# A change to a kernel

A Trainium2 kernel in raw Bass. Each change is traced through the code before it is run; then its result is given, and at the end why.

## The inputs

From the reference program:

~~~python
kernel_name = 'mk_lm_tower_d1_tok_ids1024_r4_21d450'
~~~

The reference program's inputs, by name, type and shape:

~~~text
x: int32 [32, 256]
L0_tok_codebook: float32 [2048, 256]
L0_tok_W1: float32 [256, 1024]
L0_tok_b1: float32 [1024]
L0_tok_W2: float32 [1024, 256]
L0_tok_b2: float32 [256]
L0_attn_q_w: float32 [1024, 256]
L0_attn_k_w: float32 [256, 256]
L0_attn_v_w: float32 [256, 256]
L0_attn_o_w: float32 [256, 1024]
L0_attn_dw_r: float32 [256, 1, 7]
L0_attn_pw_r: float32 [256, 256]
L0_attn_dw_i: float32 [256, 1, 7]
L0_attn_pw_i: float32 [256, 256]
L0_attn_gate_w: float32 [256, 256]
L0_attn_alpha_raw: float32 [1]
L0_ffn_gate_weight: float32 [64, 256]
L0_ffn_e_bias: float32 [64]
L0_ffn_w1: float32 [64, 128, 256]
L0_ffn_w2: float32 [64, 256, 128]
L0_ffn_w3: float32 [64, 128, 256]
L0_ffn_shared_gate: float32 [256, 256]
L0_ffn_shared_up: float32 [256, 256]
L0_ffn_shared_down: float32 [256, 256]
~~~

## The kernel

This version passes the check below. Parts that the changes do not touch are left out, as marked.

~~~python
from contextlib import ExitStack
import numpy as np
import concourse.bass as bass
from concourse import mybir
F32 = mybir.dt.float32
F16 = mybir.dt.float16
I32 = mybir.dt.int32
ALU = mybir.AluOpType
ACT = mybir.ActivationFunctionType
AX = mybir.AxisListType.X
P = 128
B, N, D = 32, 256, 256
T = B * N
TILES = T // P
DH = D // P
CODES, HID = 2048, 1024
HC = HID // P
CHUNK = 64
BINS = CHUNK // 2 + 1
LOW = 4
HIGH = BINS - LOW
TAPS = 7
PAD = TAPS - 1
# ... lines 24 to 27 left out
E, TOPK, NG, TG, FF, CAP = 64, 8, 8, 4, 128, 256
HALVES = CAP // P
XW = D + E
# ... lines 31 to 34 left out
CREDIT = 2
def finished(eng, sem, step):
    eng.wait_ge(sem, step + (1 + CREDIT))
def pool_finished(pool, k, sem, step):
    finished(pool, sem, step)
    pool.sem_inc(k.pool_waited, 1)
class Kept:
    pass
class Chain:
    def __init__(self, eng, sem):
        self.eng, self.sem, self.n = eng, sem, 0
    def mark(self, ins):
        ins.then_inc(self.sem, 1)
        self.n += 1
        return self.n
    def reach(self, n):
        self.eng.wait_ge(self.sem, n)
    def link(self, ins):
        self.reach(self.mark(ins))
    def restart(self):
        self.reach(self.n)
        self.eng.sem_clear(self.sem)
        self.n = 0
def shape_constants():
# ... lines 59 to 65 left out
    for c in range(2):
        rows = slice(c * CHUNK, (c + 1) * CHUNK)
# ... lines 68 to 74 left out
    rows = 4 * HIGH
# ... lines 76 to 93 left out
    before = (np.arange(NG)[None, :] < np.arange(NG)[:, None]).astype(float)
    tie = np.broadcast_to(np.stack([before, 1 - before]).reshape(1, 2 * NG * NG), (P, 2 * NG * NG))
    slot = np.broadcast_to(np.arange(CAP), (P, CAP))
    cols = np.zeros((P, 8))
# ... lines 98 to 104 left out
def build(nc, d, out, sizes):
    ctx = ExitStack()
    with ctx:
        def sb(name, shape, dt=F32):
            return ctx.enter_context(nc.sbuf_tensor(name, shape, dt))
# ... lines 110 to 112 left out
        k.dve_chain, k.act_chain, k.pool_chain = sem("dve_chain"), sem("act_chain"), sem("pool_chain")
        k.table = nc.dram_tensor("code_table", [CODES, 2 * D], F32)
        k.token_rows = nc.dram_tensor("token_rows", [T, XW], F32)
        k.z = sb("z", [P, TILES * D])
        k.const = sb("const", [P, sizes["c_f32"]])
        k.idft_high = sb("idft_high", [4 * HIGH, 2, 2, P])
        k.c16 = sb("c16", [P, sizes["c_f16"]], F16)
# ... lines 120 to 126 left out
        k.ident = part(P)
        k.tie = part(2 * NG * NG).rearrange("p (a g h) -> p a g h", a=2, g=NG)
        k.cols = part(8)
        k.slot_row, k.ident16, k.tile_col = k.c16[:, 0:CAP], k.c16[:, CAP:CAP + P], k.c16[:, CAP + P:CAP + P + 1]
        k.tri, k.ones = (k.c16[:, CAP + P + 2 + i * P:CAP + P + 2 + (i + 1) * P] for i in range(2))
        k.idx = sb("idx", [P, TILES], I32)
        k.alpha_raw = sb("alpha_raw", [P, 1])
        k.alpha = sb("alpha", [P, 1])
        k.low_T = sb("low_T", [P, DH, TILES * LOWC])
        k.att = sb("att", [P, GROUPS * D])
        k.counts = sb("counts", [P, 1 + E * TILES], F16)
        k.gather_idx = sb("gather_idx", [P, E, HALVES], I32)
        k.scatter_idx = sb("scatter_idx", [P, E, HALVES], I32)
        k.zeros = sb("zeros", [P, HALVES * D])[:, :]
        k.trash_zeroed, k.trash_stored, k.pool_waited = sem("trash_zeroed"), sem("trash_stored"), sem("pool_waited")
        stage_a(nc, d, k)
# ... lines 143 to 150 stand in the diff
    def __enter__(self):
        return self
    def __exit__(self, *a):
        return self.ctx.__exit__(*a)
    def sb(self, name, shape, dt=F32):
        return self.ctx.enter_context(self.nc.sbuf_tensor(f"{self.tag}_{name}", shape, dt))
    def bank(self, name, dt=F32):
        return self.ctx.enter_context(self.nc.psum_tensor(f"{self.tag}_ps_{name}", [P, 512], dt))
    def banks(self, name, n):
        return self.ctx.enter_context(self.nc.psum_tensor(f"{self.tag}_ps_{name}", [P, n, 512], F32))
    def sems(self, names):
        return [self.ctx.enter_context(self.nc.semaphore(f"{self.tag}_{n}")) for n in names.split()]
    def block(self):
        return self.ctx.enter_context(self.nc.Block())
def stage_a(nc, d, k):
    with Stage(nc, "a") as st:
        w_loaded, c_loaded = st.sems("w_loaded c_loaded")
        codes_loaded = st.sems("codes0 codes1 codes2 codes3")
        row_stored = st.sems("row_stored0 row_stored1")
        stages = st.sems("up_done gelu_done down_done row_read var_ready rstd_ready row_ready")
        up_done, gelu_done, down_done, row_read, var_ready, rstd_ready, row_ready = stages
        up = [st.bank(f"up{i}") for i in range(2)]
        down = [st.bank(f"down{i}") for i in range(2)]
# ... lines 174 to 182 left out
        rows = [zpart(2 * D) for _ in range(2)]
        stats = zpart(6)
        mv, veps, rstd = ([zpart(n) for _ in range(2)] for n in (2, 1, 1))
        block = st.block()
        @block.sync
        def _(sp):
            for s in stages:
                sp.sem_inc(s, CREDIT)
            sp.dma_start(w1, d["tok_W1"].rearrange("(c p) n -> p c n", p=P)).then_inc(w_loaded, 16)
            sp.dma_start(b1, d["tok_b1"]).then_inc(w_loaded, 16)
# ... lines 193 to 196 left out
            sp.dma_start(w2, d["tok_W2"].rearrange("(c p) n -> p c n", p=P)).then_inc(w_loaded, 16)
            sp.dma_start(b2, d["tok_b2"].partition_broadcast(P)).then_inc(w_loaded, 16)
# ... lines 199 to 204 left out
            with sp.Fori(0, 4) as g:
                for r in range(4):
                    finished(sp, row_ready, g * 4 + r)
                    sp.dma_start(k.table[bass.ds(g * 512 + r * P, P), :], rows[r % 2]).then_inc(row_stored[r % 2], 16)
# ... lines 209 to 211 left out
        def _(pe):
            pe.wait_ge(w_loaded, 16 * 4)
# ... lines 214 to 231 left out
        def _(act):
            act.wait_ge(w_loaded, 16 * 4)
            with act.Fori(0, 4) as g:
                for h in range(HC):
                    finished(act, up_done, g * HC + h)
                    if h == 0:
                        finished(act, down_done, g * 4 - 1)
                    nc.scalar.activation(hid[:, h, :], up[h % 2][:, :], ACT.Gelu_apprx_tanh,
                                         bias=b1[:, h:h + 1]).then_inc(gelu_done, 1)
            act.wait_ge(c_loaded, 16 * 5)
            nc.scalar.activation(k.alpha[:, 0:1], k.alpha_raw[:, :], ACT.Sigmoid)
        @block.gpsimd
        def _(pool):
            pool.wait_ge(c_loaded, 16 * 5)
            with pool.Fori(0, 8) as i:
                for par in range(2):
                    pool_finished(pool, k, var_ready, 2 * i + par)
                    nc.gpsimd.tensor_tensor(rstd[par], veps[par], k.cols[:, 4:5], ALU.pow).then_inc(rstd_ready, 1)
        @block.vector
        def _(dve):
            ch = Chain(dve, k.dve_chain)
            dve.wait_ge(w_loaded, 16 * 4)
            with dve.Fori(0, 4) as g:
                for r in range(4):
# ... lines 256 to 258 left out
                    nc.vector.tensor_tensor(row[:, D:2 * D], down[r % 2][:, 0:D], b2, ALU.add).then_inc(row_read, 1)
# ... lines 260 to 262 left out
                    nc.vector.tensor_scalar(veps[r % 2], mv[r % 2][:, 1:2], 1e-5, None, ALU.add).then_inc(var_ready, 1)
# ... lines 264 to 266 left out
                    nc.vector.tensor_tensor(row[:, D:2 * D], row[:, 0:D], row[:, D:2 * D], ALU.add).then_inc(row_ready, 1)
                ch.restart()
def stage_b(nc, d, k):
    with Stage(nc, "b") as st:
        w_loaded, pads_zeroed = st.sems("w_loaded pads_zeroed")
        rows_gathered = st.sems("rows_gathered0 rows_gathered1 rows_gathered2 rows_gathered3")
        idx_ready = st.sems("idx_ready")[0]
        stages = st.sems("dft_done gate_mm gate_turned mixed back_mm low_copied high_copied first_tap gate_ready gate_copied "
# ... lines 275 to 280 left out
        rows = [st.sb(f"rows{i}", [P, 2, 2 * D]) for i in range(4)]
# ... lines 282 to 287 left out
        gate = [st.sb(f"gate{i}", [P, 2 * D]) for i in range(4)]
        total = [st.sb(f"total{i}", [P, 2 * D]) for i in range(2)]
        spec_ps = st.banks("spec", 2)
        gate_ps, turn_ps = st.bank("gate"), st.bank("turn")
        mix_ps, back_ps = st.banks("mix", 2), st.banks("back", 2)
        block = st.block()
        BATCHES, PAIRS = B, B // 2
        @block.sync
        def _(sp):
            for s in stages:
                sp.sem_inc(s, CREDIT)
            sp.dma_start(pw[:, :, :, :], d["pw_T"].rearrange("r (c p) n -> p r c n", p=P)).then_inc(w_loaded, 16)
            sp.dma_start(gate_w[:, :, :], d["gate_wT"].rearrange("(c p) n -> p c n", p=P)).then_inc(w_loaded, 16)
            sp.dma_start(dw[:, :, :, :], d["dw"].rearrange("p (r c t) -> p r c t", r=2, c=DH)).then_inc(w_loaded, 16)
        @block.gpsimd
        def _(pool):
            def gather(s, slot):
                nc.gpsimd.tensor_copy(tile_idx[slot][:, :], k.idx[:, bass.ds(s * 2, 2)]).then_inc(idx_ready, 1)
                pool.wait_ge(idx_ready, s + 1)
                pool.sem_inc(k.pool_waited, 1)
                for t in range(2):
                    nc.gpsimd.indirect_dma_start(rows[slot][:, t, :], None, k.table[:, :],
                                                 bass.IndirectOffsetOnAxis(ap=tile_idx[slot][:, t:t + 1], axis=0),
                                                 bounds_check=CODES - 1).then_inc(rows_gathered[slot], 16)
# ... lines 312 to 322 left out
            def step(i, c, more=True):
                s = 4 * i + c
                slot = (c + 2) % 4
# ... lines 326 to 342 left out
        def _(pe):
            def spectrum(i, c):
                s, slot = 4 * i + c, c % 4
# ... lines 346 to 390 left out
            def body(i, j, last=PAIRS):
                pair, s = 2 * i + j, 4 * i + 2 * j
# ... lines 393 to 421 left out
        def _(act):
            def unpack(s, u, pair, pair_par):
# ... lines 424 to 427 left out
                for c in range(DH):
                    ins = nc.scalar.activation(high[pair_par][:, c, :, u, :, PAD:],
# ... lines 430 to 432 left out
            def tap0(s, pair, pair_par):
                finished(act, high_copied, s)
                finished(act, gelu_done, pair - 2)
                for c in range(DH):
                    for r in range(2):
                        last = nc.scalar.activation(conv[pair_par][:, c, r, :, :],
# ... lines 439 to 441 left out
            def gate_fn(s, u):
                finished(act, gate_mm, s)
                finished(act, gate_turned, s - 2)
                nc.scalar.activation(spread[u][:, :, :], gate_ps[:, 0:DH * 4].unsqueeze(2).to_broadcast([P, DH * 4, CHUNK]),
                                     ACT.Tanh, scale=0.5 / CHUNK).then_inc(gate_ready, 1)
# ... lines 447 to 463 left out
            def body(i, j, last=PAIRS):
                pair, s, nxt = 2 * i + j, 4 * i + 2 * j, (2 * j + 2) % 4
                if last > 2:
                    unpack(s + 4, 0, pair + 2, j % 2)
                mix_copy(s, 0)
                if last > 2:
                    unpack(s + 5, 1, pair + 2, j % 2)
                if last > 1:
                    gate_fn(s + 2, 0)
                mix_copy(s + 1, 1)
                if last > 2:
                    tap0(s + 5, pair + 2, j % 2)
                if last > 1:
                    gate_copy(s + 2, nxt)
                    gate_fn(s + 3, 1)
                    gate_copy(s + 3, nxt + 1)
                    gelu(pair + 1, (j + 1) % 2)
# ... lines 481 to 497 left out
        def _(dve):
            ch = Chain(dve, k.dve_chain)
            def convolve(pair, par):
                finished(dve, first_tap, pair)
                done = [0] * 4
# ... lines 503 to 521 left out
            def body(i, j, last=PAIRS):
                pair, s = 2 * i + j, 4 * i + 2 * j
                if last > 1:
                    convolve(pair + 1, (j + 1) % 2)
                for u in range(2):
                    sum_up(s + u, (2 * j + u) % 4)
# ... lines 528 to 541 left out
def stage_c(nc, d, k):
    with Stage(nc, "c") as st:
        w_loaded = st.sems("w_loaded")[0]
        stages = st.sems("rows_ready q_mm kv_mm q_copied kv_copied scores_mm biased max_ready exp_done normed turned "
                         "turned_act turned_dve values_mm values_act values_dve out_mm out_copied low_scaled")
# ... lines 547 to 552 left out
        rows = st.sb("rows", [P, DH, P])
# ... lines 554 to 565 left out
        block = st.block()
        INV = 1.0 / float(np.sqrt(HD))
        @block.sync
        def _(sp):
            for s in stages:
                sp.sem_inc(s, CREDIT)
            for w, name in ((q_w, "q_T"), (k_w, "k_T"), (v_w, "v_T"), (o_w, "o_T")):
                sp.dma_start(w[:, :, :], d[name].rearrange("(c p) n -> p c n", p=P)).then_inc(w_loaded, 16)
        @block.gpsimd
        def _(pool):
            with pool.Fori(0, GROUPS) as g:
                pool_finished(pool, k, kv_mm, g - 1)
                nc.gpsimd.tensor_copy(rows[:, :, :], k.low_T[:, :, bass.ds(g * P, P)]).then_inc(rows_ready, 1)
# ... lines 579 to 636 left out
        def _(act):
            with act.Fori(0, GROUPS) as g:
# ... lines 639 to 645 left out
                for n in range(4):
                    finished(act, max_ready, g * 4 + n)
                    for i in range(4):
                        ins = nc.scalar.activation(prob[:, n, i, :], prob[:, n, i, :], ACT.Exp, scale=INV,
# ... lines 650 to 661 left out
        def _(dve):
# ... lines 663 to 693 left out
def stage_d(nc, d, k, out):
    QT = 4
    STEPS = TILES // QT
    QE = QT * E
    with Stage(nc, "d") as st:
        w_loaded, counts_zeroed = st.sems("w_loaded counts_zeroed")
        rows_stored = st.sems("rows_stored0 rows_stored1")
        out_stored = st.sems("out_stored0 out_stored1")
        stages = st.sems("low_mm h_ready var_ready rstd_ready x_ready turned xT_ready route_mm scores_ready chosen counts_mm "
# ... lines 703 to 707 left out
        down = st.sb("down", [P, DH, D])
# ... lines 709 to 711 left out
        xT = [st.sb(f"xT{i}", [P, DH, QT * P]) for i in range(2)]
# ... lines 713 to 726 left out
        before = st.sb("before", [P, E], F16)
        wsum, winv = st.sb("wsum", [P, QT]), st.sb("winv", [P, QT])
        silu = [st.sb(f"silu{i}", [P, QT * P]) for i in range(2)]
        hidden = [st.sb(f"hidden{i}", [P, QT * P]) for i in range(2)]
        res = [st.sb(f"res{i}", [P, QT, D]) for i in range(2)]
        low_ps, x_ps = st.banks("low", 2), st.banks("x", 2)
        route_ps, count_ps = st.bank("route"), st.bank("count")
        gate_ps, up_ps = st.bank("gate"), st.bank("up")
        block = st.block()
        @block.sync
        def _(sp):
# ... lines 738 to 756 left out
        def _(pool):
            pool.wait_ge(k.trash_zeroed, 1)
            pool.dma_start(out[T:T + CAP, :].rearrange("(t p) n -> p t n", p=P),
                           k.zeros.rearrange("p (t n) -> p t n", t=HALVES)).then_inc(k.trash_stored, 16)
            with pool.Fori(0, STEPS) as s:
                pool_finished(pool, k, var_ready, s)
                nc.gpsimd.tensor_tensor(rstd[:, :], veps[:, :], k.cols[:, 4:5].to_broadcast([P, QT]), ALU.pow
                                        ).then_inc(rstd_ready, 1)
            pool.wait_ge(k.trash_stored, 16)
        @block.tensor
        def _(pe):
            def step(i, par):
# ... lines 769 to 787 left out
                for f in range(2):
# ... lines 789 to 793 left out
                    mm.then_inc(up_mm, 1)
# ... lines 795 to 799 left out
                mm.then_inc(down_mm, 1)
# ... lines 801 to 809 left out
                mm.then_inc(counts_mm, 1)
            pe.wait_ge(w_loaded, 16 * 4)
# ... lines 812 to 816 left out
        def _(act):
            with act.Fori(0, STEPS // 2) as i:
                for par in range(2):
                    s = 2 * i + par
                    finished(act, turned, s)
                    finished(act, down_mm, s - 2)
                    nc.scalar.activation(xT[par][:, :, :].rearrange("p c n -> p (c n)"),
                                         x_ps[:, :, :].rearrange("p c n -> p (c n)"), ACT.Copy).then_inc(xT_ready, 1)
                    finished(act, route_mm, s)
                    finished(act, chosen, s - 1)
                    finished(act, rows_ready, s - 1)
                    nc.scalar.activation(scores[:, :], route_ps[:, 0:QE], ACT.Sigmoid).then_inc(scores_ready, 1)
                    for f in range(2):
                        finished(act, up_mm, s * 2 + f)
                        finished(act, hidden_ready, s * 2 + (f - 2))
                        nc.scalar.activation(silu[f][:, :], gate_ps[:, :], ACT.Sigmoid).then_inc(silu_done, 1)
        @block.vector
        def _(dve):
# ... lines 835 to 837 left out
            def token_norm(s, par):
# ... lines 839 to 843 left out
                nc.vector.tensor_copy(veps[:, :], k.cols[:, 4:5].to_broadcast([P, QT])).then_inc(h_ready, 1)
# ... lines 845 to 852 left out
                nc.vector.tensor_scalar(veps[:, :], mv[:, :, 1], 1e-5, None, ALU.add).then_inc(var_ready, 1)
                finished(dve, rstd_ready, s)
                dve.wait_ge(rows_stored[par], (s - par) * 8)
                for t in range(QT):
                    ins = nc.vector.tensor_scalar(x[par][:, t, 0:D], h[par][:, t, :], mv[:, t, 0:1], rstd[:, t:t + 1],
                                                  ALU.subtract, ALU.mult)
                ins.then_inc(x_ready, 1)
            def choose(s, par):
# ... lines 861 to 874 left out
                for t in range(QT):
                    other = gs[:, t, :].unsqueeze(1).to_broadcast([P, NG, NG])
                    own = gs[:, t, :].unsqueeze(2).to_broadcast([P, NG, NG])
# ... lines 878 to 900 left out
            def weights(s, par):
# ... lines 902 to 907 left out
                nc.vector.scalar_tensor_tensor(out=w, in0=w, scalar=SCALE, in1=winv[:, :].unsqueeze(2).to_broadcast([P, QT, E]),
                                               op0=ALU.mult, op1=ALU.mult).then_inc(rows_ready, 1)
            def shared_expert(s, par):
                for f in range(2):
                    finished(dve, silu_done, s * 2 + f)
                    finished(dve, down_mm, s - 1)
                    ch.link(tt(silu[f][:, :], gate_ps[:, :], silu[f][:, :], ALU.mult))
                    tt(hidden[f][:, :], up_ps[:, :], silu[f][:, :], ALU.mult).then_inc(hidden_ready, 1)
            def count(s):
                finished(dve, counts_mm, s)
                to = k.counts[:, 1:].rearrange("p (e t) -> p t e", e=E)[:, bass.ds(s * QT, QT), :]
                nc.vector.tensor_scalar(to, count_ps[:, 0:QE].rearrange("p (t e) -> p t e", t=QT), COUNT_MAX, None, ALU.min
                                        ).then_inc(counted, 1)
                ch.link(nc.vector.tensor_reduce(sel_sum[:, :], sel[:, :].rearrange("p (t e) -> p e t", t=QT), AX, ALU.add))
                tt(before[:, :], before[:, :], sel_sum[:, :], ALU.add).then_inc(total_ready, 1)
            ch.link(nc.vector.memset(k.zeros, 0.0))
            nc.vector.memset(before[:, :], 0.0).then_inc(counts_zeroed, 1)
            nc.vector.memset(k.counts[:, 0:1], 0.0).then_inc(counts_zeroed, 1)
            nc.vector.memset(l3[:, :], 0.0).then_inc(k.trash_zeroed, 1)
            ch.restart()
            dve.wait_ge(w_loaded, 16 * 4)
            with dve.Fori(0, STEPS // 2) as i:
                for par in range(2):
                    s = 2 * i + par
                    token_norm(s, par)
                    shared_expert(s, par)
                    choose(s, par)
                    weights(s, par)
                    finished(dve, down_mm, s)
                    dve.wait_ge(out_stored[par], i * 16)
                    for b in range(2):
                        ins = tt(res[par][:, 2 * b:2 * b + 2, :].rearrange("p t n -> p (t n)"), x_ps[:, b, :],
                                 h[par][:, 2 * b:2 * b + 2, :].rearrange("p t n -> p (t n)"), ALU.add)
# ... lines 941 to 1192 stand in the diff
       ("q_T", [D, NH * HD], F32), ("k_T", [D, NKV * 2 * HD], F32), ("v_T", [D, NKV * HD], F32), ("o_T", [NH * HD, D], F32),
       ("route_T", [D, E], F32), ("e_bias", [1, E], F32), ("shared_T", [D, 2 * D], F32), ("down_T", [D, D], F32),
       ("experts", [E, P, 3 * D], F32)]
def kernel(x, L0_tok_codebook, L0_tok_W1, L0_tok_b1, L0_tok_W2, L0_tok_b2, L0_attn_q_w, L0_attn_k_w, L0_attn_v_w,
           L0_attn_o_w, L0_attn_dw_r, L0_attn_pw_r, L0_attn_dw_i, L0_attn_pw_i, L0_attn_gate_w, L0_attn_alpha_raw,
           L0_ffn_gate_weight, L0_ffn_e_bias, L0_ffn_w1, L0_ffn_w2, L0_ffn_w3, L0_ffn_shared_gate, L0_ffn_shared_up,
           L0_ffn_shared_down):
    import numpy as _np
    import concourse.bacc as _bacc
    from concourse.bass_utils import run_bass_kernel_spmd as _run
    def c(a):
        return _np.ascontiguousarray(a)
    def a_(a):
        return _np.asarray(a)
    f32, high, f16 = shape_constants()
    dw = _np.stack([a_(L0_attn_dw_r)[:, 0], a_(L0_attn_dw_i)[:, 0]]).reshape(2, DH, P, TAPS).transpose(2, 0, 1, 3)
    k_T = a_(L0_attn_k_w).reshape(NKV, 1, HD, D).repeat(2, 1).reshape(NKV * 2 * HD, D).T
    w1, w3 = (a_(w).transpose(0, 2, 1).reshape(E, DH, P, FF).transpose(0, 2, 1, 3).reshape(E, P, DH * FF)
              for w in (L0_ffn_w1, L0_ffn_w3))
    w2 = a_(L0_ffn_w2).transpose(0, 2, 1)
    arrays = {
        "x": c(a_(x).reshape(TILES, P).T), "codes_T": c(a_(L0_tok_codebook).T), "tok_W1": c(L0_tok_W1),
        "tok_b1": c(a_(L0_tok_b1).reshape(HC, P).T), "tok_W2": c(L0_tok_W2), "tok_b2": c(a_(L0_tok_b2).reshape(1, D)),
        "alpha_raw": c(a_(L0_attn_alpha_raw).reshape(1, 1)),
        "pw_T": c(_np.stack([a_(L0_attn_pw_r).T, a_(L0_attn_pw_i).T])), "gate_wT": c(a_(L0_attn_gate_w).T),
        "dw": c(dw.reshape(P, -1)), "q_T": c(a_(L0_attn_q_w).T), "k_T": c(k_T), "v_T": c(a_(L0_attn_v_w).T),
# ... lines 1219 to 1235 left out
~~~

## The check

Each version is built for the chip and then run in the instruction-level simulator with its race detector on. The run must end, and the outputs must be finite and agree with the reference within bounds. A version can fail by a data race, a semaphore race, a deadlock, NaN or inf, wrong values, a read of memory that it has not written, or a refusal by the build. The simulator fills memory that was never written with NaN and refuses most reads of bytes that still belong to an earlier tile. The race detector takes semaphore waits and drains, with what follows from them, as order. Queue order serves between TensorE's matmuls and transposes, except in the row-tile case below; on another engine it does not order a compute instruction's write after an earlier compute instruction's read, whatever the distance. It also counts as data races, when nothing orders them, two engines on one PSUM bank and 32-partition quadrant, reads included; two matmuls from different row tiles of one tiling mode into one bank and quadrant; and two Pool instructions in which different Q7 cores both read or both write the same 16 partitions, the cores being counted from each operand's start partition. A wait on an engine's compute instruction covers its earlier compute instructions. Most reads of SBUF or PSUM bytes last written under another tensor's name are refused, padding included.

## Change 1, to the kernel above

~~~diff
--- before.py
+++ after.py
@@ -143,8 +143,7 @@
         stage_b(nc, d, k)
         stage_c(nc, d, k)
         stage_d(nc, d, k, out)
-        stage_e(nc, d, k)
-        stage_f(nc, d, k, out)
+        stage_e(nc, d, k, out)
 class Stage:
     def __init__(self, nc, tag):
         self.nc, self.tag, self.ctx = nc, tag, ExitStack()
@@ -941,252 +940,277 @@
                     ins.then_inc(out_ready, 1)
                     count(s)
                 ch.restart()
-def stage_e(nc, d, k):
-    STEPS = E // 2
+def stage_e(nc, d, k, out):
+    PAIRS, LEAD, AHEAD, ROUND = E // 2, 4, 3, 4
+    LOOPS = (PAIRS - LEAD) // 2
     with Stage(nc, "e") as st:
-        stages = st.sems("counts_mm copied bounds_ready tile_found picked compared indices_ready col_ready")
-        counts_mm, copied, bounds_ready, tile_found, picked, compared, indices_ready, col_ready = stages
-        cts = [st.sb(f"cts{i}", [P, P], F16) for i in range(2)]
-        bounds = [st.sb(f"bounds{i}", [P, 2]) for i in range(2)]
-        hot = [st.sb(f"hot{i}", [P, CAP], F16) for i in range(2)]
+        w_loaded = st.sems("w_loaded0 w_loaded1 w_loaded2 w_loaded3")
+        gathered = st.sems("gathered0 gathered1 gathered2 gathered3")
+        added = st.sems("added0 added1")
+        gi_ready, si_ready = st.sems("gi_ready si_ready")
+        stages = st.sems("counts_mm counts_copied bounds_ready tile_found picked compared indices_ready turned xT_ready "
+                         "gate_mm up_mm gate_ready hidden_ready down_mm weights_ready scaled")
+        (counts_mm, counts_copied, bounds_ready, tile_found, picked, compared, indices_ready, turned, xT_ready,
+         gate_mm, up_mm, gate_ready, hidden_ready, down_mm, weights_ready, scaled) = stages
+        cts = st.sb("cts", [P, P], F16)
+        bounds = st.sb("bounds", [P, 2])
+        hot = st.sb("hot", [P, CAP], F16)
         below = st.sb("below", [P, 2, HALVES, P])
         fine = st.sb("fine", [P, 2 * HALVES])
         token = st.sb("token", [P, 2 * HALVES])
         empty = st.sb("empty", [P, 2 * HALVES])
-        col_ps = [st.bank(f"col{i}") for i in range(2)]
-        pick_ps = [st.banks(f"pick{i}", 2) for i in range(2)]
-        block = st.block()
-        @block.sync
-        def _(sp):
-            for s in stages:
-                sp.sem_inc(s, CREDIT)
-        @block.tensor
-        def _(pe):
-            def columns(s, par):
-                finished(pe, copied, s - 2)
-                finished(pe, bounds_ready, s - 2)
-                now = k.counts[:, bass.ds(s * P + 1, P)]
-                last = k.counts[:, bass.ds(s * P, P)]
-                nc.tensor.matmul(col_ps[par][:, 0:P], now, k.ident16, start=True, stop=True)
-                nc.tensor.matmul(col_ps[par][:, P:P + 1], last, k.ident16[:, P - 1:P], start=True, stop=True
-                                 ).then_inc(counts_mm, 1)
-            def pick(s, par):
-                finished(pe, tile_found, s)
-                finished(pe, copied, s)
-                finished(pe, compared, s - 2)
-                for e in range(2):
-                    rows = slice(e * TILES, (e + 1) * TILES)
-                    for hf in range(HALVES):
-                        w = hot[par][rows, hf * P:(hf + 1) * P]
-                        nc.tensor.matmul(pick_ps[par][:, e, hf * P:(hf + 1) * P], w, cts[par][rows, :], start=True, stop=True)
-                        mm = nc.tensor.matmul(pick_ps[par][:, e, CAP + hf:CAP + hf + 1], w, k.tile_col[rows, :],
-                                              start=True, stop=True)
-                mm.then_inc(picked, 1)
-            columns(0, 0)
-            with pe.Fori(0, STEPS // 2 - 1) as i:
-                for par in range(2):
-                    s = 2 * i + par
-                    columns(s + 1, 1 - par)
-                    pick(s, par)
-            columns(STEPS - 1, 1)
-            pick(STEPS - 2, 0)
-            pick(STEPS - 1, 1)
-        @block.scalar
-        def _(act):
-            with act.Fori(0, STEPS // 2) as i:
-                for par in range(2):
-                    s = 2 * i + par
-                    finished(act, counts_mm, s)
-                    finished(act, tile_found, s - 2)
-                    nc.scalar.activation(bounds[par][:, 0:1], col_ps[par][:, P - 1:P], ACT.Copy)
-                    nc.scalar.activation(bounds[par][:, 1:2], col_ps[par][:, P:P + 1], ACT.Copy, scale=k.cols[:, 5:6]
-                                         ).then_inc(bounds_ready, 1)
-                    finished(act, picked, s - 2)
-                    nc.scalar.activation(cts[par][:, :], col_ps[par][:, 0:P], ACT.Copy).then_inc(copied, 1)
-        @block.vector
-        def _(dve):
-            ch = Chain(dve, k.dve_chain)
-            def find_tile(s, par):
-                finished(dve, bounds_ready, s)
-                finished(dve, picked, s - 2)
-                ch.link(nc.vector.tensor_scalar(hot[par][:, :], k.slot_row, bounds[par][:, 1:2], None, ALU.is_ge))
-                nc.vector.scalar_tensor_tensor(out=hot[par][:, :], in0=k.slot_row, scalar=bounds[par][:, 0:1],
-                                               in1=hot[par][:, :], op0=ALU.is_lt, op1=ALU.mult).then_inc(tile_found, 1)
-            def find_token(s, par):
-                finished(dve, picked, s)
-                for hf in range(HALVES):
-                    ch.mark(nc.vector.tensor_scalar(below[:, :, hf, :], pick_ps[par][:, :, hf * P:(hf + 1) * P],
-                                                    k.cols[:, hf:hf + 1], None, ALU.is_le))
-                ch.reach(ch.n)
-                ch.link(nc.vector.tensor_reduce(fine[:, :], below[:, :, :, :].rearrange("p e h n -> p (e h) n"), AX, ALU.add))
-                ch.mark(nc.vector.tensor_scalar(empty[:, :], fine[:, :], P - 0.5, None, ALU.is_ge))
-                nc.vector.scalar_tensor_tensor(out=token[:, :].rearrange("p (e h) -> p e h", e=2),
-                                               in0=pick_ps[par][:, :, CAP:CAP + HALVES], scalar=float(P),
-                                               in1=fine[:, :].rearrange("p (e h) -> p e h", e=2),
-                                               op0=ALU.mult, op1=ALU.add).then_inc(compared, 1)
-                finished(dve, compared, s)
-                ch.reach(ch.n)
-                pair = token[:, :].rearrange("p (e h) -> p e h", e=2)
-                ch.mark(nc.vector.tensor_copy(k.gather_idx[:, bass.ds(2 * s, 2), :], pair))
-                ch.link(nc.vector.tensor_tensor(empty[:, :].rearrange("p (e h) -> p e h", e=2),
-                                                empty[:, :].rearrange("p (e h) -> p e h", e=2),
-                                                k.cols[:, 2:4].unsqueeze(1).to_broadcast([P, 2, HALVES]), ALU.mult))
-                nc.vector.tensor_tensor(k.scatter_idx[:, bass.ds(2 * s, 2), :], pair,
-                                        empty[:, :].rearrange("p (e h) -> p e h", e=2), ALU.add).then_inc(indices_ready, 1)
-            find_tile(0, 0)
-            ch.restart()
-            with dve.Fori(0, STEPS // 2 - 1) as i:
-                for par in range(2):
-                    s = 2 * i + par
-                    find_tile(s + 1, 1 - par)
-                    find_token(s, par)
-                ch.restart()
-            find_tile(STEPS - 1, 1)
-            find_token(STEPS - 2, 0)
-            find_token(STEPS - 1, 1)
-            ch.restart()
-def stage_f(nc, d, k, out):
-    with Stage(nc, "f") as st:
-        w_loaded = st.sems("w_loaded0 w_loaded1")
-        gathered = st.sems("gathered0 gathered1")
-        added = st.sems("added0 added1")
-        gi_ready, si_ready = st.sems("gi_ready si_ready")
-        stages = st.sems("turned xT_ready up_mm gate_ready hidden_ready down_mm weights_ready scaled")
-        turned, xT_ready, up_mm, gate_ready, hidden_ready, down_mm, weights_ready, scaled = stages
-        w = [st.sb(f"w{i}", [P, 3 * D]) for i in range(2)]
-        x = [st.sb(f"x{i}", [P, HALVES, XW]) for i in range(2)]
-        gi = [st.sb(f"gi{i}", [P, HALVES], I32) for i in range(2)]
+        w = [st.sb(f"w{i}", [P, 3 * D]) for i in range(ROUND)]
+        x = [st.sb(f"x{i}", [P, HALVES, XW]) for i in range(ROUND)]
+        gi = [st.sb(f"gi{i}", [P, HALVES], I32) for i in range(ROUND)]
         si = [st.sb(f"si{i}", [P, HALVES], I32) for i in range(2)]
         xT = [st.sb(f"xT{i}", [P, DH, CAP]) for i in range(2)]
         gate = [st.sb(f"gate{i}", [P, CAP]) for i in range(2)]
         hidden = [st.sb(f"hidden{i}", [P, CAP]) for i in range(2)]
         wcol = [st.sb(f"wcol{i}", [P, HALVES]) for i in range(2)]
         y = [st.sb(f"y{i}", [P, HALVES, D]) for i in range(2)]
-        x_ps, up_ps, down_ps = ([st.bank(f"{n}{i}") for i in range(2)] for n in ("x", "up", "down"))
+        x_ps = [st.bank(f"x{i}") for i in range(2)]
+        gate_ps, up_ps, down_ps, col_ps = (st.bank(n) for n in ("gate", "up", "down", "col"))
+        pick_ps = st.banks("pick", 2)
         block = st.block()
+        def seen(s_sems, i, c):
+            return s_sems[c % ROUND], 32 * i + 32 * (c // ROUND + 1)
         @block.sync
         def _(sp):
             for s in stages:
                 sp.sem_inc(s, CREDIT)
-            with sp.Fori(0, E // 2) as i:
-                for par in range(2):
-                    finished(sp, down_mm, 2 * i + (par - 2))
-                    sp.dma_start(w[par][:, :], d["experts"][bass.ds(2 * i + par, 1), :, :].rearrange("a p n -> p (a n)")
-                                 ).then_inc(w_loaded[par], 16)
+            def load(i, c):
+                sp.dma_start(w[c][:, :], d["experts"][bass.ds(ROUND * i + c, 1), :, :].rearrange("a p n -> p (a n)")
+                             ).then_inc(w_loaded[c], 16)
+            for c in range(ROUND):
+                load(0, c)
+            with sp.Fori(1, E // ROUND) as i:
+                for c in range(ROUND):
+                    finished(sp, down_mm, ROUND * i + (c - ROUND))
+                    load(i, c)
         @block.gpsimd
         def _(pool):
-            def gather(s, par):
-                pool_finished(pool, k, weights_ready, s - 2)
-                pool_finished(pool, k, turned, s - 2)
-                nc.gpsimd.tensor_copy(gi[par][:, :], k.gather_idx[:, bass.ds(s, 1), :].rearrange("p a h -> p (a h)")
+            def gather(i, c):
+                s, slot = ROUND * i + c, c % ROUND
+                pool_finished(pool, k, indices_ready, (ROUND // 2) * i + c // 2)
+                if not (isinstance(s, int) and s < ROUND):
+                    pool_finished(pool, k, weights_ready, s - ROUND)
+                    pool_finished(pool, k, turned, s - ROUND)
+                nc.gpsimd.tensor_copy(gi[slot][:, :], k.gather_idx[:, bass.ds(s, 1), :].rearrange("p a h -> p (a h)")
                                       ).then_inc(gi_ready, 1)
                 pool.wait_ge(gi_ready, s + 1)
                 pool.sem_inc(k.pool_waited, 1)
                 for hf in range(HALVES):
-                    nc.gpsimd.indirect_dma_start(x[par][:, hf, :], None, k.token_rows[:, :],
-                                                 bass.IndirectOffsetOnAxis(ap=gi[par][:, hf:hf + 1], axis=0),
-                                                 bounds_check=T - 1).then_inc(gathered[par], 16)
-            def add(s, par, before, own):
+                    nc.gpsimd.indirect_dma_start(x[slot][:, hf, :], None, k.token_rows[:, :],
+                                                 bass.IndirectOffsetOnAxis(ap=gi[slot][:, hf:hf + 1], axis=0),
+                                                 bounds_check=T - 1).then_inc(gathered[slot], 16)
+            def add(i, c):
+                s, par = ROUND * i + c, c % 2
                 nc.gpsimd.tensor_copy(si[par][:, :], k.scatter_idx[:, bass.ds(s, 1), :].rearrange("p a h -> p (a h)")
                                       ).then_inc(si_ready, 1)
                 pool.wait_ge(si_ready, s + 1)
                 pool.sem_inc(k.pool_waited, 1)
                 pool_finished(pool, k, scaled, s)
-                pool.wait_ge(added[1 - par], before)
-                pool.sem_inc(k.pool_waited, 1)
+                if not (isinstance(s, int) and s == 0):
+                    pool.wait_ge(added[1 - par], 64 * i + 32 * ((c + 1) // 2))
+                    pool.sem_inc(k.pool_waited, 1)
                 for hf in range(HALVES):
                     nc.gpsimd.indirect_dma_start(out[:, :], bass.IndirectOffsetOnAxis(ap=si[par][:, hf:hf + 1], axis=0),
                                                  y[par][:, hf, :], None, bounds_check=T + CAP - 1, compute_op=ALU.add
                                                  ).then_inc(added[par], 16)
-            gather(0, 0)
-            gather(1, 1)
-            with pool.Fori(0, E // 2 - 1) as i:
-                add(2 * i, 0, 32 * i, 32 * i)
-                gather(2 * i + 2, 0)
-                add(2 * i + 1, 1, 32 * i + 32, 32 * i)
-                gather(2 * i + 3, 1)
-            n = E // 2 - 1
-            add(E - 2, 0, 32 * n, 32 * n)
-            add(E - 1, 1, 32 * n + 32, 32 * n)
-            pool.wait_ge(added[0], 32 * (n + 1))
-            pool.wait_ge(added[1], 32 * (n + 1))
+            for c in range(AHEAD):
+                gather(0, c)
+            for c in range(ROUND):
+                gather(0, c + AHEAD)
+                add(0, c)
+            with pool.Fori(1, LOOPS) as i:
+                for c in range(ROUND):
+                    gather(i, c + AHEAD)
+                    add(i, c)
+            for c in range(2 * ROUND):
+                if c + AHEAD < 2 * ROUND:
+                    gather(LOOPS, c + AHEAD)
+                add(LOOPS, c)
+            for s in added:
+                pool.wait_ge(s, 32 * (E // 2))
         @block.tensor
         def _(pe):
-            def turn(s, par, i):
-                pe.wait_ge(gathered[par], i * 32 + 32)
+            def columns(q):
+                finished(pe, counts_copied, q - 1)
+                now = k.counts[:, bass.ds(q * P + 1, P)]
+                last = k.counts[:, bass.ds(q * P, P)]
+                nc.tensor.matmul(col_ps[:, 0:P], now, k.ident16, start=True, stop=True)
+                nc.tensor.matmul(col_ps[:, P:P + 1], last, k.ident16[:, P - 1:P], start=True, stop=True
+                                 ).then_inc(counts_mm, 1)
+            def pick(q):
+                finished(pe, tile_found, q)
+                finished(pe, counts_copied, q)
+                finished(pe, compared, q - 1)
+                for e in range(2):
+                    rows = slice(e * TILES, (e + 1) * TILES)
+                    for hf in range(HALVES):
+                        one = hot[rows, hf * P:(hf + 1) * P]
+                        nc.tensor.matmul(pick_ps[:, e, hf * P:(hf + 1) * P], one, cts[rows, :], start=True, stop=True)
+                        mm = nc.tensor.matmul(pick_ps[:, e, CAP + hf:CAP + hf + 1], one, k.tile_col[rows, :],
+                                              start=True, stop=True)
+                mm.then_inc(picked, 1)
+            def turn(i, c):
+                s, slot, par = ROUND * i + c, c % ROUND, c % 2
+                pe.wait_ge(*seen(gathered, i, c))
                 finished(pe, xT_ready, s - 2)
                 for hf in range(HALVES):
-                    for c in range(DH):
-                        mm = nc.tensor.transpose(x_ps[par][:, c * CAP + hf * P:c * CAP + (hf + 1) * P],
-                                                 x[par][:, hf, c * P:(c + 1) * P], k.ident)
+                    for h in range(DH):
+                        mm = nc.tensor.transpose(x_ps[par][:, h * CAP + hf * P:h * CAP + (hf + 1) * P],
+                                                 x[slot][:, hf, h * P:(h + 1) * P], k.ident)
                 mm.then_inc(turned, 1)
-            def expand(s, par, i):
+            def expand(i, c):
+                s, slot, par = ROUND * i + c, c % ROUND, c % 2
                 finished(pe, xT_ready, s)
-                finished(pe, hidden_ready, s - 2)
-                pe.wait_ge(w_loaded[par], i * 16 + 16)
-                for m in range(2):
-                    for c in range(DH):
-                        mm = nc.tensor.matmul(up_ps[par][:, m * CAP:(m + 1) * CAP],
-                                              w[par][:, m * D + c * FF:m * D + (c + 1) * FF], xT[par][:, c, :],
-                                              start=c == 0, stop=c == DH - 1)
-                mm.then_inc(up_mm, 1)
-            def contract(s, par):
+                finished(pe, hidden_ready, s - 1)
+                pe.wait_ge(w_loaded[slot], 16 * i + 16 * (c // ROUND + 1))
+                for m, (ps, done) in enumerate(((gate_ps, gate_mm), (up_ps, up_mm))):
+                    for h in range(DH):
+                        mm = nc.tensor.matmul(ps[:, 0:CAP], w[slot][:, m * D + h * FF:m * D + (h + 1) * FF], xT[par][:, h, :],
+                                              start=h == 0, stop=h == DH - 1)
+                    mm.then_inc(done, 1)
+            def contract(i, c):
+                s, slot, par = ROUND * i + c, c % ROUND, c % 2
                 finished(pe, hidden_ready, s)
-                finished(pe, scaled, s - 2)
+                finished(pe, scaled, s - 1)
                 for hf in range(HALVES):
-                    mm = nc.tensor.matmul(down_ps[par][:, hf * D:(hf + 1) * D], hidden[par][:, hf * P:(hf + 1) * P],
-                                          w[par][:, 2 * D:3 * D], start=True, stop=True)
+                    mm = nc.tensor.matmul(down_ps[:, hf * D:(hf + 1) * D], hidden[par][:, hf * P:(hf + 1) * P],
+                                          w[slot][:, 2 * D:3 * D], start=True, stop=True)
                 mm.then_inc(down_mm, 1)
-            turn(0, 0, 0)
-            expand(0, 0, 0)
-            with pe.Fori(0, E // 2 - 1) as i:
-                turn(2 * i + 1, 1, i)
-                contract(2 * i, 0)
-                expand(2 * i + 1, 1, i)
-                turn(2 * i + 2, 0, i + 1)
-                contract(2 * i + 1, 1)
-                expand(2 * i + 2, 0, i + 1)
-            turn(E - 1, 1, E // 2 - 1)
-            contract(E - 2, 0)
-            expand(E - 1, 1, E // 2 - 1)
-            contract(E - 1, 1)
+            def body(i, c, slots=True, more=True):
+                if more:
+                    turn(i, c + 1)
+                if slots:
+                    (columns if c % 2 == 0 else pick)(2 * i + (c // 2 + LEAD))
+                contract(i, c)
+                if more:
+                    expand(i, c + 1)
+            for q in range(LEAD):
+                columns(q)
+                pick(q)
+            turn(0, 0)
+            expand(0, 0)
+            with pe.Fori(0, LOOPS) as i:
+                for c in range(ROUND):
+                    body(i, c)
+            for c in range(2 * ROUND):
+                body(LOOPS, c, slots=False, more=c < 2 * ROUND - 1)
         @block.scalar
         def _(act):
-            def scale(s, par, i):
+            def column_copies(q):
+                finished(act, counts_mm, q)
+                finished(act, tile_found, q - 1)
+                nc.scalar.activation(bounds[:, 0:1], col_ps[:, P - 1:P], ACT.Copy)
+                nc.scalar.activation(bounds[:, 1:2], col_ps[:, P:P + 1], ACT.Copy, scale=k.cols[:, 5:6]
+                                     ).then_inc(bounds_ready, 1)
+                finished(act, picked, q - 1)
+                nc.scalar.activation(cts[:, :], col_ps[:, 0:P], ACT.Copy).then_inc(counts_copied, 1)
+            def turn_copy(s, par):
+                finished(act, turned, s)
+                finished(act, up_mm, s - 2)
+                nc.scalar.activation(xT[par][:, :, :].rearrange("p c n -> p (c n)"), x_ps[par][:, :], ACT.Copy
+                                     ).then_inc(xT_ready, 1)
+            def gate_fn(s, par):
+                finished(act, gate_mm, s)
+                finished(act, hidden_ready, s - 2)
+                nc.scalar.activation(gate[par][:, :], gate_ps[:, 0:CAP], ACT.Sigmoid).then_inc(gate_ready, 1)
+            def scale(i, c):
+                s, par = ROUND * i + c, c % 2
                 finished(act, down_mm, s)
                 finished(act, weights_ready, s)
-                act.wait_ge(added[par], i * 32)
+                if not (isinstance(s, int) and s < 2):
+                    act.wait_ge(added[par], 64 * i + 32 * (c // 2))
                 for hf in range(HALVES):
-                    ins = nc.scalar.activation(y[par][:, hf, :], down_ps[par][:, hf * D:(hf + 1) * D], ACT.Copy,
+                    ins = nc.scalar.activation(y[par][:, hf, :], down_ps[:, hf * D:(hf + 1) * D], ACT.Copy,
                                                scale=wcol[par][:, hf:hf + 1])
                 ins.then_inc(scaled, 1)
-            with act.Fori(0, E // 2) as i:
-                for par in range(2):
-                    s = 2 * i + par
-                    finished(act, turned, s)
-                    finished(act, up_mm, s - 2)
-                    nc.scalar.activation(xT[par][:, :, :].rearrange("p c n -> p (c n)"), x_ps[par][:, :], ACT.Copy
-                                         ).then_inc(xT_ready, 1)
-                    finished(act, up_mm, s)
-                    finished(act, hidden_ready, s - 2)
-                    nc.scalar.activation(gate[par][:, :], up_ps[par][:, 0:CAP], ACT.Sigmoid).then_inc(gate_ready, 1)
-                    scale(s, par, i)
+            def body(i, c, slots=True, more=True):
+                s = ROUND * i + c
+                if more:
+                    turn_copy(s + 1, (c + 1) % 2)
+                if slots and c % 2 == 0:
+                    column_copies(2 * i + (c // 2 + LEAD))
+                scale(i, c)
+                if more:
+                    gate_fn(s + 1, (c + 1) % 2)
+            for q in range(LEAD):
+                column_copies(q)
+            turn_copy(0, 0)
+            gate_fn(0, 0)
+            for c in range(ROUND):
+                body(0, c)
+            with act.Fori(1, LOOPS) as i:
+                for c in range(ROUND):
+                    body(i, c)
+            for c in range(2 * ROUND):
+                body(LOOPS, c, slots=False, more=c < 2 * ROUND - 1)
         @block.vector
         def _(dve):
             ch = Chain(dve, k.dve_chain)
-            with dve.Fori(0, E // 2) as i:
-                for par in range(2):
-                    s = 2 * i + par
-                    dve.wait_ge(gathered[par], i * 32 + 32)
-                    finished(dve, scaled, s - 2)
-                    nc.vector.tensor_copy(wcol[par][:, :], x[par][:, :, bass.ds(2 * i + (D + par), 1)]
-                                          .rearrange("p h a -> p (h a)")).then_inc(weights_ready, 1)
-                    finished(dve, gate_ready, s)
-                    finished(dve, down_mm, s - 2)
-                    ch.link(nc.vector.tensor_tensor(gate[par][:, :], up_ps[par][:, 0:CAP], gate[par][:, :], ALU.mult))
-                    nc.vector.tensor_tensor(hidden[par][:, :], up_ps[par][:, CAP:2 * CAP], gate[par][:, :], ALU.mult
-                                            ).then_inc(hidden_ready, 1)
+            def find_tile(q):
+                finished(dve, bounds_ready, q)
+                finished(dve, picked, q - 1)
+                ch.link(nc.vector.tensor_scalar(hot[:, :], k.slot_row, bounds[:, 1:2], None, ALU.is_ge))
+                nc.vector.scalar_tensor_tensor(out=hot[:, :], in0=k.slot_row, scalar=bounds[:, 0:1],
+                                               in1=hot[:, :], op0=ALU.is_lt, op1=ALU.mult).then_inc(tile_found, 1)
+            def find_token(q):
+                finished(dve, picked, q)
+                for hf in range(HALVES):
+                    ch.mark(nc.vector.tensor_scalar(below[:, :, hf, :], pick_ps[:, :, hf * P:(hf + 1) * P],
+                                                    k.cols[:, hf:hf + 1], None, ALU.is_le))
+                ch.reach(ch.n)
+                ch.link(nc.vector.tensor_reduce(fine[:, :], below[:, :, :, :].rearrange("p e h n -> p (e h) n"), AX, ALU.add))
+                ch.mark(nc.vector.tensor_scalar(empty[:, :], fine[:, :], P - 0.5, None, ALU.is_ge))
+                nc.vector.scalar_tensor_tensor(out=token[:, :].rearrange("p (e h) -> p e h", e=2),
+                                               in0=pick_ps[:, :, CAP:CAP + HALVES], scalar=float(P),
+                                               in1=fine[:, :].rearrange("p (e h) -> p e h", e=2),
+                                               op0=ALU.mult, op1=ALU.add).then_inc(compared, 1)
+                finished(dve, compared, q)
+                ch.reach(ch.n)
+                pair = token[:, :].rearrange("p (e h) -> p e h", e=2)
+                ch.mark(nc.vector.tensor_copy(k.gather_idx[:, bass.ds(2 * q, 2), :], pair))
+                ch.link(nc.vector.tensor_tensor(empty[:, :].rearrange("p (e h) -> p e h", e=2),
+                                                empty[:, :].rearrange("p (e h) -> p e h", e=2),
+                                                k.cols[:, 2:4].unsqueeze(1).to_broadcast([P, 2, HALVES]), ALU.mult))
+                nc.vector.tensor_tensor(k.scatter_idx[:, bass.ds(2 * q, 2), :], pair,
+                                        empty[:, :].rearrange("p (e h) -> p e h", e=2), ALU.add).then_inc(indices_ready, 1)
+            def weight_columns(i, c):
+                s, slot, par = ROUND * i + c, c % ROUND, c % 2
+                dve.wait_ge(*seen(gathered, i, c))
+                finished(dve, scaled, s - 2)
+                nc.vector.tensor_copy(wcol[par][:, :], x[slot][:, :, bass.ds(s + D, 1)].rearrange("p h a -> p (h a)")
+                                      ).then_inc(weights_ready, 1)
+            def act_mul(i, c):
+                s, par = ROUND * i + c, c % 2
+                finished(dve, gate_ready, s)
+                finished(dve, down_mm, s - 2)
+                ch.link(nc.vector.tensor_tensor(gate[par][:, :], gate_ps[:, 0:CAP], gate[par][:, :], ALU.mult))
+                finished(dve, up_mm, s)
+                nc.vector.tensor_tensor(hidden[par][:, :], up_ps[:, 0:CAP], gate[par][:, :], ALU.mult
+                                        ).then_inc(hidden_ready, 1)
+            def body(i, c, slots=True, more=True):
+                if more:
+                    weight_columns(i, c + 1)
+                if slots:
+                    (find_tile if c % 2 == 0 else find_token)(2 * i + (c // 2 + LEAD))
+                if more:
+                    act_mul(i, c + 1)
+            for q in range(LEAD):
+                find_tile(q)
+                find_token(q)
+            weight_columns(0, 0)
+            act_mul(0, 0)
+            ch.restart()
+            with dve.Fori(0, LOOPS) as i:
+                for c in range(ROUND):
+                    body(i, c)
                 ch.restart()
+            for c in range(2 * ROUND):
+                body(LOOPS, c, slots=False, more=c < 2 * ROUND - 1)
+            ch.restart()
 _IN = [("x", [P, TILES], I32), ("codes_T", [D, CODES], F32), ("tok_W1", [D, HID], F32), ("tok_b1", [P, HC], F32),
        ("tok_W2", [HID, D], F32), ("tok_b2", [1, D], F32), ("alpha_raw", [1, 1], F32),
        ("pw_T", [2, D, D], F32), ("gate_wT", [D, D], F32), ("dw", [P, 2 * DH * TAPS], F32),
~~~

### Trace

1. The hunks, in order.
 - `build`: the two calls become `stage_e(nc, d, k, out)`.
 - Stage names: 28 semaphores, 16 of them credited. `cts`, `bounds` and `hot` become single; `w`, `x` and `gi` become four deep.
 - PSUM: `x0`, `x1`, `gate`, `up`, `down`, `col`, and `pick` with two banks.
 - Sync: four weight loads, then a loop over rounds 1 to 15.
 - Pool: gathers run three experts ahead, adds follow; first and last rounds are peeled.
 - Tensor: `columns`, `pick`, `turn`, `expand`, `contract`, interleaved.
 - Scalar: `column_copies`, `turn_copy`, `gate_fn`, `scale`.
 - Vector: `find_tile`, `find_token`, `weight_columns`, `act_mul`.

2. Capacity. The banks are 2+4+2 = 8, exactly the eight 2 KiB banks the Trainium skill's PSUM page gives. Each `x_ps` holds 2×256 fp32 = 512 columns; `down_ps` 512; `col_ps` 129; each pick bank 258. SBUF growth is 6 KiB for `w`, 5 KiB for `x`, and a few KiB of finder tiles now living beside them. Stage d alone shows `res`, `xT`, `silu` and `hidden` at 24 KiB, besides `x` and `h`. The total cannot be formed, and growth is modest.

3. Trip counts. TILES = 64, E = 64, PAIRS = 32, LOOPS = 14. The loops cover s = 0..55 and the tail, with i = 14 and c = 0..7, covers 56..63. The slots index is `2 * i + (c // 2 + LEAD)`: 4 at s = 0, 31 at i = 13, c = 2 or 3. The prologue does 0..3, so each pair is done once.

4. Do Pool counts match? In the peeled round, gathers 0, 1, 2 come first, then 3..6. The loop at i = 1 starts with 7, at i = 13 ends with 58; the tail issues 59..63. For `pool_finished(pool, k, indices_ready, (ROUND // 2) * i + c // 2)`, s = 7 has i = 1, c = 3, giving pair 3. Expert 63 gives 28+3 = 31. Exact.

5. Are gather slots overwritten early? Slot 0 is refilled for s = 4 after `weights_ready` 0 and `turned` 0, the only readers of `x[0]`. Both came after `gathered[0]` reached 32, so the DMAs' reads of `gi[0]` have ended too. `seen(gathered, i, c)` for s = 4 as (0, 4) gives 64; for s = 63 as (14, 7), 448+64 = 512, which is 16 fills. Every wait demands both half-gathers in full, as the Trainium skill's DMA page requires.

6. Scatter counts. `64 * i + 32 * ((c + 1) // 2)` at s = 5 (i = 1, c = 1) is 96, the even adds 0, 2, 4. At s = 63 it is 896+128 = 1024, all 32 even adds. `scale` waits on `64 * i + 32 * (c // 2)`: s = 5 gives 64, odd adds 1 and 3. So `y[par]` is free. `si[par]` is rewritten at s only after add s-1 waited for s-2. Final waits are 32×32 = 1024 each.

7. Weight ring. Slot c is reloaded for round i after `finished(sp, down_mm, ROUND * i + (c - ROUND))`, the last reader. Expert 63 waits for 224+32 = 256, sixteen loads.

8. Finder, now single buffered. `columns(q)` waits for `counts_copied` q-1, which covers the earlier `col_ps` reads for `bounds` on Scalar. `bounds` is rewritten after `tile_found` q-1, `cts` and `hot` after `picked` q-1, and `pick_ps` after `compared` q-1. For q = 0 each step is -1, a wait for 2, met by CREDIT. On Vector, `token` and `empty` were read by the scatter write of q-1; the next `ch.reach(ch.n)` waits on a later Vector instruction, which covers those reads. `fine` is covered by `finished(dve, compared, q)`.

9. Row tiles in `pick`: rows 0..63 write bank e = 0 and rows 64..127 bank e = 1. No bank receives two row tiles. A later start in one bank only clears bits of finished single-matmul results, so no sum is lost.

10. Expert PSUM. `expand(s)` waits for `hidden_ready` s-1, after Scalar's gate read and Vector's two reads. Vector reads `gate_ps` only after `gate_ready`, so Scalar and Vector do not meet there; `finished(dve, up_mm, s)` guards `up_ps`. `contract(s)` waits for `scaled` s-1. `turn(s)` waits for `xT_ready` s-2. No two engines share a bank unordered.

11. SBUF double buffers: `xT` waits on `up_mm` s-2, `gate` on `hidden_ready` s-2, `hidden` on `down_mm` s-2, `wcol` on `scaled` s-2. `x[slot][:, :, bass.ds(s + D, 1)]` selects weight column D+s. All are in range.

12. Can the loops deadlock? Take s = 4. Tensor: turn 5, columns 6, contract 4, expand 5. Scalar: turn_copy 5, column_copies 6, scale 4, gate_fn 5. Vector: weight_columns 5, find_tile 6, act_mul 5. `contract(4)` needs `hidden_ready` 4 from the previous Vector body. `gate_fn(5)` needs `expand(5)`, which needs `turn_copy(5)`, earlier on Scalar. At s = 5, `pick(6)` needs tile and copy 6, both from the previous body. Turn 5 needs gather 5, issued in Pool's step 2 after add 1. Pair 6 finishes at s = 5, before gather 12 is due at step 9. No cycle appears. In the prologue, Tensor, Scalar and Vector run pairs 0..3 without needing Pool.

13. Chain bookkeeping. The prologue ends with `ch.restart()`, so the Vector loop starts at n = 0; each trip and the tail end the same way. Only Vector waits on that semaphore.

14. Are credits ordered before engine increments? `counts_mm` through `compared` are, since each producer first waits on a semaphore credited later or on its own. `weights_ready` follows a wait on `scaled`, the last credit. `turned` follows `xT_ready`, and `gate_mm` follows `w_loaded`, whose DMA is issued after all credits. `indices_ready` differs: Vector raises it after seeing credits only up to `compared`. Pool's first wait for 3 is normally credit 2 plus pair 0, but three Vector increments without the credit could also reach 3.

15. Does that alternative break anything? Either way pair 0 is complete, because Vector raises the count in order. The wait for 4 similarly implies pair 1. The credit follows Sync's preceding `sem_inc` directly, while pair 0 needs a long Vector chain. So no data are exposed early; what remains is whether the detector objects to the ambiguity on paper. The printed lines do not settle that, and it is the main doubt.

16. Inputs from stage d. `token_rows` and `k.counts` are complete at its end as far as the printed code shows; the tail of its Sync block is left out. The old stage e had no wait on d's DMA semaphores either, so any order of those stores before the gathers came from stage d or its block end, which remain.

17. Weighing. Values, slots, banks and queues all close. The riskiest new access is Pool's read of `k.gather_idx` while Vector writes later pairs; `pool_finished(pool, k, indices_ready, ...)` closes it. The residual risk is a semaphore race on that same count from the Sync credit. The forecast is a pass, with C as the alternative.

Verdict before the run: it passes the check (chance of passing: 62 in 100).

### Result

The version failed with a semaphore race.

~~~text
SemaphoreRace: DVE (I-3836) increments semaphore 207:e_indices_ready from 4 to 5 and is not ordered after Pool (I-2650)'s wait for it >= 3, which can be met by SP (I-2592) (incremented it to 2) and also by this update: on hardware the wait may pass after either.
~~~

## Trying a fix

Step 14 found it: DVE's increments are not ordered after SP's credit. Pool's wait for 3 means credit 2 plus pair 0; pair 2's update, 4 to 5, could replace the credit. DVE must inherit the credit, so `indices_ready` must be credited before `compared`.

~~~diff
--- before.py
+++ after.py
@@ -949,7 +949,7 @@
         added = st.sems("added0 added1")
         gi_ready, si_ready = st.sems("gi_ready si_ready")
-        stages = st.sems("counts_mm counts_copied bounds_ready tile_found picked compared indices_ready turned xT_ready "
+        stages = st.sems("counts_mm counts_copied bounds_ready tile_found picked indices_ready compared turned xT_ready "
                          "gate_mm up_mm gate_ready hidden_ready down_mm weights_ready scaled")
-        (counts_mm, counts_copied, bounds_ready, tile_found, picked, compared, indices_ready, turned, xT_ready,
+        (counts_mm, counts_copied, bounds_ready, tile_found, picked, indices_ready, compared, turned, xT_ready,
          gate_mm, up_mm, gate_ready, hidden_ready, down_mm, weights_ready, scaled) = stages
         cts = st.sb("cts", [P, P], F16)
~~~

`pick(0)` waits for `compared` at 2, which only Sync's credit can supply. With the new order that wait also follows the `indices_ready` credit, and `find_token(0)` inherits it through `picked` before raising the count. Every later Vector increment is then ordered after both counted updates. No count, total or allocation changes. The remaining risk is a second fault that the early stop hid, in the pipelined loops or the SBUF neighbours. Chance of passing: 86 in 100.

The patched version passed the check.

The run confirms that the reordered credit removes the race and that no second fault lay behind it; nothing was run on a chip. The patch cures the fault and adds no wait. The cause's "must be credited before `compared`" is too strong: a Vector wait for 2 on `indices_ready` ahead of its first `find_token` would also supply the order. Stage e shows no other place to mend.

## Why change 1 failed

The deciding rule is the race check's: an increment that a wait did not count is safe when ordered after the wait, or after the increments that the wait counted. Pair 2 was ordered after neither the wait nor the credit.

A chip would read the right indices either way: the credit is only 2, so Pool's first wait needs at least one Vector increment, and these come in pair order after the index writes.

The earlier kernel credited and raised `indices_ready` too, but no printed line waited on it.

The trace in hindsight. Step 14 reached the cause: "three Vector increments without the credit could also reach 3". Step 15 then left it unsettled as the main doubt, and step 17 kept it only as a residual risk. Step 15's remark that the credit comes soon while pair 0 "needs a long Vector chain" is timing, not order. Its finding that no data are exposed early is right, but answers the chip's question rather than the check's, which lists a semaphore race as a failure of its own. Step 12 already held the missing half, that Vector runs pairs 0..3 "without needing Pool", so pair 2 cannot be ordered after Pool's first wait.

Step 14 also explains `compared` loosely. `find_token` waits on `picked`, credited earlier than `compared`; the protection comes through `pick`, whose `finished(pe, compared, q - 1)` sees the credit of `compared` before raising `picked`. The patched version relies on that same path.

To carry over. When a change adds a wait on a semaphore that starts from a credit, check that each increment the wait does not count is ordered after the wait, or after the credit and the other increments that it counts, by the order in the code and not by timing; if neither holds and the producer can run far enough ahead to meet the threshold alone, this checker can report a semaphore race even where the data are safe.
